# A change to a kernel

A Trainium2 kernel in Tile for eight cores. Each change is traced through the code before it is run; then its result is given, and at the end why.

## The reference

~~~python
import numpy as np
import jax
import jax.numpy as jnp
def _softmax(x, axis=-1):
    return jax.nn.softmax(x, axis=axis)
def _gelu(x):
    return jax.nn.gelu(x, approximate=True)
def _silu(x):
    return jax.nn.silu(x)
def _sigmoid(x):
    return jax.nn.sigmoid(x)
def _layernorm(x, axis=-1, eps=1e-05):
    m = jnp.mean(x, axis=axis, keepdims=True)
    v = jnp.var(x, axis=axis, keepdims=True)
    return (x - m) / jnp.sqrt(v + eps)
def _scatter_add(tgt, idx, src, axis=0):
    return tgt.at[idx].add(src)
def _segment_sum(src, seg, n):
    return jax.ops.segment_sum(src, seg, n)
kernel_name = 'mk_adj_resnorm_d2_adj_r2_957858'
def setup_float32(seed: int=0):
    np.random.seed(seed)
    _w = jnp.asarray
    def _rec_inputs():
        import jax
        import jax.numpy as jnp
        _gk = jax.random.key(0)
        x = -0.000125 + 0.9999 * jax.random.normal(jax.random.fold_in(_gk, 1), (16, 512, 512), jnp.float32)
        _a = jax.random.bernoulli(jax.random.fold_in(_gk, 2), 0.00390625, (16, 512, 512))
        _a = jnp.logical_or(_a, jnp.swapaxes(_a, -1, -2))
        _a = jnp.logical_or(_a, jnp.eye(512, dtype=bool))
        _af = _a.astype(jnp.float32)
        _af = _af * jax.random.uniform(jax.random.fold_in(_gk, 3), (16, 512, 512), jnp.float32, 0.05, 0.999994)
        adj = _af
        return (x, adj)
    x, adj = _rec_inputs()
    def _L0_gnn_setup():
        import jax, jax.numpy as jnp
        import numpy as np
        B, N, H, E = (64, 256, 512, 4)
        BN_EPS = 1e-05
        key = jax.random.key(0)
        ks = jax.random.split(key, 6)
        x = jax.random.normal(ks[0], (B, N, H), dtype=jnp.float32)
        adj = jax.random.uniform(ks[1], (B, N, N), dtype=jnp.float32)
        stdv = 1.0 / np.sqrt(H)
        expert_w = jax.random.uniform(ks[2], (E, H, H), minval=-stdv, maxval=stdv, dtype=jnp.float32)
        r_std = 1.0 / np.sqrt(H)
        router_w = jax.random.uniform(ks[3], (H, E), minval=-r_std, maxval=r_std, dtype=jnp.float32)
        router_b = jax.random.uniform(ks[4], (E,), minval=-r_std, maxval=r_std, dtype=jnp.float32)
        bn_gamma = jnp.ones((E, H), dtype=jnp.float32)
        bn_beta = jnp.zeros((E, H), dtype=jnp.float32)
        return {'x': x, 'adj': adj, 'router_w': router_w, 'router_b': router_b, 'expert_w': expert_w, 'bn_gamma': bn_gamma, 'bn_beta': bn_beta}
    _L0_gnn_all = _L0_gnn_setup()
    _L0_gnn_in = {k: v for k, v in _L0_gnn_all.items() if k in ('router_w', 'router_b', 'expert_w', 'bn_gamma', 'bn_beta')}
    del _L0_gnn_all
    def _L1_gnn_setup():
        import jax, jax.numpy as jnp
        import numpy as np
        NUM_HEADS = 16
        key = jax.random.key(0)
        ks = jax.random.split(key, 7)
        B, N, D = (16, 256, 512)
        return {'x': jax.random.normal(ks[0], (B, N, D), dtype=jnp.float32), 'spatial_encoding': jax.random.normal(ks[1], (B, N, N), dtype=jnp.float32), 'edge_encoding': jax.random.normal(ks[2], (B, N, N), dtype=jnp.float32), 'Wq': jax.random.normal(ks[3], (D, D), dtype=jnp.float32) * D ** (-0.5), 'Wk': jax.random.normal(ks[4], (D, D), dtype=jnp.float32) * D ** (-0.5), 'Wv': jax.random.normal(ks[5], (D, D), dtype=jnp.float32) * D ** (-0.5), 'Wo': jax.random.normal(ks[6], (D, D), dtype=jnp.float32) * D ** (-0.5)}
    _L1_gnn_all = _L1_gnn_setup()
    _L1_gnn_in = {k: v for k, v in _L1_gnn_all.items() if k in ('Wq', 'Wk', 'Wv', 'Wo')}
    del _L1_gnn_all
    return {'x': x, 'adj': adj, 'L0_gnn_router_w': _L0_gnn_in['router_w'], 'L0_gnn_router_b': _L0_gnn_in['router_b'], 'L0_gnn_expert_w': _L0_gnn_in['expert_w'], 'L0_gnn_bn_gamma': _L0_gnn_in['bn_gamma'], 'L0_gnn_bn_beta': _L0_gnn_in['bn_beta'], 'L1_gnn_Wq': _L1_gnn_in['Wq'], 'L1_gnn_Wk': _L1_gnn_in['Wk'], 'L1_gnn_Wv': _L1_gnn_in['Wv'], 'L1_gnn_Wo': _L1_gnn_in['Wo']}
def reference_float32(x, adj, L0_gnn_router_w, L0_gnn_router_b, L0_gnn_expert_w, L0_gnn_bn_gamma, L0_gnn_bn_beta, L1_gnn_Wq, L1_gnn_Wk, L1_gnn_Wv, L1_gnn_Wo):
    import jax
    import jax.numpy as jnp
    def _L0_gnn_ref(x, adj, router_w, router_b, expert_w, bn_gamma, bn_beta):
        import jax, jax.numpy as jnp
        import numpy as np
        B, N, H, E = (64, 256, 512, 4)
        BN_EPS = 1e-05
        scores = x.mean(axis=1) @ router_w + router_b
        top1 = jnp.argmax(scores, axis=-1)
        n_exp = expert_w.shape[0]
        W = expert_w[top1]
        support = jnp.einsum('bnh,bhk->bnk', x, W)
        out = jnp.einsum('bnm,bmk->bnk', adj, support)
        s = jax.ops.segment_sum(out.sum(axis=1), top1, num_segments=n_exp)
        ss = jax.ops.segment_sum((out * out).sum(axis=1), top1, num_segments=n_exp)
        cnt = jax.ops.segment_sum(jnp.ones_like(top1, dtype=out.dtype), top1, num_segments=n_exp) * out.shape[1]
        cnt = jnp.maximum(cnt, 1.0)[:, None]
        mean = s / cnt
        var = ss / cnt - mean * mean
        m = mean[top1][:, None, :]
        inv = jax.lax.rsqrt(var[top1][:, None, :] + BN_EPS)
        y = (out - m) * inv * bn_gamma[top1][:, None, :] + bn_beta[top1][:, None, :]
        return jax.nn.relu(y)
    def _L1_gnn_ref(x, spatial_encoding, edge_encoding, Wq, Wk, Wv, Wo):
        import jax, jax.numpy as jnp
        import numpy as np
        NUM_HEADS = 16
        B, N, D = x.shape
        H = NUM_HEADS
        hd = D // H
        scale = D ** (-0.5)
        def split_heads(t):
            return t.reshape(B, N, H, hd).transpose(0, 2, 1, 3)
        q = split_heads(x @ Wq.T)
        k = split_heads(x @ Wk.T)
        v = split_heads(x @ Wv.T)
        bias = (spatial_encoding + edge_encoding)[:, None]
        a = jnp.einsum('bhnd,bhmd->bhnm', q, k) * scale + bias
        row_nonzero = jnp.any(a != 0, axis=-1, keepdims=True)
        a = jnp.where(row_nonzero, a, -jnp.inf)
        p = jax.nn.softmax(a, axis=-1)
        p = jnp.where(jnp.isnan(p), 0.0, p)
        o = jnp.einsum('bhnm,bhmd->bhnd', p, v)
        o = o.transpose(0, 2, 1, 3).reshape(B, N, D)
        return o @ Wo.T
    x = _layernorm(x + _L0_gnn_ref(x, adj, L0_gnn_router_w, L0_gnn_router_b, L0_gnn_expert_w, L0_gnn_bn_gamma, L0_gnn_bn_beta), axis=-1)
    x = _layernorm(x + _L1_gnn_ref(x, adj, adj, L1_gnn_Wq, L1_gnn_Wk, L1_gnn_Wv, L1_gnn_Wo), axis=-1)
    return x
_drawn_inputs = setup_float32
def setup_float32(seed=0):
    import zlib
    import numpy as np
    out = dict(_drawn_inputs(seed))
    spreads = {'L0_gnn_bn_gamma': (1.0, 0.2), 'L0_gnn_bn_beta': (0.0, 0.1)}
    factors = {'L1_gnn_Wq': 3.478, 'L1_gnn_Wk': 3.484}
    for name, (base, spread) in spreads.items():
        noise = np.random.default_rng([zlib.crc32(name.encode()), seed]).standard_normal(out[name].shape)
        drawn = base * np.exp(spread * noise) if base else spread * noise
        out[name] = jnp.asarray(drawn.astype(out[name].dtype))
    for name, factor in factors.items():
        out[name] = (out[name] * factor).astype(out[name].dtype)
    return out
def setup_inputs():
    return {k: jnp.asarray(v).astype(jnp.bfloat16) for k, v in setup_float32(0).items()}
def reference(**inputs):
    out = reference_float32(**{k: v.astype(jnp.float32) for k, v in inputs.items()})
    return jax.tree.map(lambda v: v.astype(jnp.bfloat16), out)
~~~

## The kernel

This version passes the check below. Parts that the changes do not touch are left out, as marked.

~~~python
import contextlib
from collections import deque
import numpy as np
import concourse.bass as bass
from concourse import mybir
from concourse.kernels.custom_comms.operand import get_peer_info
from concourse.libnrt import ArmIdentity
F32 = mybir.dt.float32
BF16 = mybir.dt.bfloat16
I32 = mybir.dt.int32
AF = mybir.ActivationFunctionType
ALU = mybir.AluOpType
AX = mybir.AxisListType
PE = mybir.EngineType.PE
POOL = mybir.EngineType.Pool
ACT = mybir.EngineType.Activation
DVE = mybir.EngineType.DVE
SP = mybir.EngineType.SP
NB = 2
N = 512
D = 512
T = 4
NE = 4
NH = 16
HD = 32
BN_EPS = 1e-5
LN_EPS = 1e-5
LMID = 10.0
LDEV = 50.0
NG = 2 * T + 2
ADJ2 = 36.0
QK = 64.0
G_QK = 24
GROUPS = [list(range(8))]
def input_shard_spec():
    return {
        "x": (("core_a", "core_b", "hbm"), None, None),
        "adj": (("core_a", "core_b", "hbm"), None, None),
    }
def kernel(tc, ins, outs):
    nc = tc.nc
    x, adj, out = ins["x"], ins["adj"], outs[0]
    pid = nc.sync.partition_id()
    ident_np = np.eye(128, dtype=np.float32)
    sel_np = np.zeros((128, 16), np.float32)
    for p in range(128):
        sel_np[p, p % 8] = 1.0
    sel_np[0:8, 8] = 1.0
    sel_np[8:16, 9] = 1.0
    sel_np[:, 10:14] = np.arange(4)[None, :]
    ident_d = nc.inline_tensor(ident_np, "ident_f32")
    sel_d = nc.inline_tensor(sel_np, "sel_f32")
    pa_of = {}
    for k in range(128):
        a = ArmIdentity(k, n=128)
        pa_of[a.logical] = a.pa
    with contextlib.ExitStack() as st:
        cp = st.enter_context(tc.sbuf_pool(name="const", bufs=1))
        wp = st.enter_context(tc.sbuf_pool(name="work", bufs=1))
        pp = st.enter_context(tc.sbuf_pool(name="probs", bufs=2))
        sp = st.enter_context(tc.sbuf_pool(name="small", bufs=2))
        ps = st.enter_context(tc.psum_pool(name="ps", bufs=5))
        po = st.enter_context(tc.psum_pool(name="po", bufs=2))
        pf = st.enter_context(tc.psum_pool(name="pf", bufs=1))
        def bank(dt=F32):
            return ps.tile([128, 512 if dt == F32 else 1024], dt, name="s", tag="s")
        def olbank(dt=F32):
            return po.tile([128, 512 if dt == F32 else 1024], dt, name="ol", tag="ol")
        def fbank():
            return pf.tile([128, 512], F32, name="f", tag="f")
        ms = contextlib.ExitStack()
        st.enter_context(ms)
        ms.enter_context(tc.manual_schedule(engines={PE, ACT, DVE, SP}))
        nc.scalar.preload_act_table_set("natural_log_exp_and_others")
        xn = [wp.tile([128, T, D], BF16, name=f"xn{b}", tag=f"A{b}") for b in range(NB)]
        an = [wp.tile([128, T, N], BF16, name=f"an{b}", tag=f"B{b}") for b in range(NB)]
        identf = cp.tile([128, 128], F32, name="identf")
        self32 = cp.tile([128, 16], F32, name="self32")
        rwb = cp.tile([128, T, NE], BF16, name="rwb")
        rbb = cp.tile([128, NE], BF16, name="rbb")
        gb = cp.tile([32, 128], BF16, name="gb")
        wraw = {}
        def load_w(w):
            wraw[w] = wp.tile([128, T, D], BF16, name=f"raw{w}", tag=f"R{w}")
            nc.sync.dma_start(out=wraw[w][:], in_=ins[f"L1_gnn_{w}"][:, :].rearrange("(t p) h -> p t h", p=128))
        nc.scalar.dma_start(out=identf[:], in_=ident_d[:, :])
        for b in range(NB):
            xv = x[b].rearrange("(t p) d -> p t d", p=128)
            av_ = adj[b].rearrange("(t p) m -> p t m", p=128)
            for dst, src in ((an[b], av_), (xn[b], xv)):
                if b == 0:
                    for i in range(2):
                        nc.sync.dma_start(out=dst[:, 2 * i : 2 * i + 2, :], in_=src[:, 2 * i : 2 * i + 2, :])
                else:
                    nc.sync.dma_start(out=dst[:], in_=src)
        for w in ("Wq", "Wk", "Wv"):
            load_w(w)
        nc.scalar.dma_start(out=rwb[:], in_=ins["L0_gnn_router_w"][:, :].rearrange("(t p) e -> p t e", p=128))
        nc.scalar.dma_start(out=rbb[:], in_=ins["L0_gnn_router_b"][:].partition_broadcast(128))
        nc.gpsimd.dma_start(out=self32[:], in_=sel_d[:, :])
        nc.gpsimd.dma_start(out=gb[0:16, :], in_=ins["L0_gnn_bn_gamma"][:, :].rearrange("e (t k) -> (e t) k", k=128))
        nc.gpsimd.dma_start(out=gb[16:32, :], in_=ins["L0_gnn_bn_beta"][:, :].rearrange("e (t k) -> (e t) k", k=128))
        warm = cp.tile([128, 512], BF16, name="warm")
        nc.vector.memset(warm[:], 0.0)
        def warm_pe(n, mk=fbank, w=None):
            w = mk() if w is None else w
            for _ in range(n):
                nc.tensor.matmul(w[:], lhsT=warm[:, 0:128], rhs=warm[:], start=True, stop=True)
        warm_pe(6)
        ones_f = cp.tile([128, 128], F32, name="ones_f")
        nc.vector.memset(ones_f[:], 1.0)
        ones32 = cp.tile([128, 32], BF16, name="ones32")
        nc.vector.memset(ones32[:], 1.0)
        head32 = cp.tile([128, 32], BF16, name="head32")
# ... lines 115 to 117 left out
        inv_d = cp.tile([128, 1], BF16, name="inv_d")
        nc.vector.memset(inv_d[:], 1.0 / D)
        eps = cp.tile([128, 1], F32, name="eps")
        nc.vector.memset(eps[:], LN_EPS)
        identb = cp.tile([128, 128], BF16, name="identb")
        nc.vector.tensor_copy(identb[:], identf[:])
        rwf = cp.tile([128, T, NE], F32, name="rwf")
        nc.vector.tensor_copy(rwf[:], rwb[:])
        def rsqrt_ln(dst, src):
            nc.scalar.activation(dst, src, AF.Ln, bias=eps[:])
        def rsqrt_exp(dst):
            nc.scalar.activation(dst, dst, AF.Exp, scale=-0.5)
        def rsqrt_eps(dst, src):
            rsqrt_ln(dst, src)
            rsqrt_exp(dst)
        xT = [wp.tile([128, T, N], BF16, name=f"xT{b}", tag=f"X{b}") for b in range(NB)]
        aT = [wp.tile([128, T, N], BF16, name=f"aT{b}", tag=f"D{b}") for b in range(NB)]
        eT = [wp.tile([128, T, N], BF16, name=f"eT{b}") for b in range(NB)]
        oT = [wp.tile([128, T, N], BF16, name=f"oT{b}", tag=f"Z{b}") for b in range(NB)]
        tT = [wp.tile([128, T, N], BF16, name=f"tT{b}", tag=f"F{b}") for b in range(NB)]
        wsel = [wp.tile([128, T, D], BF16, name=f"wsel{b}", tag=f"C{b}") for b in range(NB)]
        ST = cp.tile([128, NB, T, 2], F32, name="ST")
        xs = cp.tile([128, NB, T], F32, name="xs")
        sc = cp.tile([1, NB, NE], F32, name="sc")
        oh1 = cp.tile([1, NB, NE], F32, name="oh1")
        oh = cp.tile([128, NB, NE], F32, name="oh")
        idx = cp.tile([1, NB], I32, name="idx")
        iota = self32[:, 10:14]
        def transpose4(src, outs_, t_outer):
            order = [(t, h) for t in range(T) for h in range(T)] if t_outer else [(t, h) for h in range(T) for t in range(T)]
            for t, h in order:
                nc.tensor.transpose(
                    outs_[h][:, t * 128 : (t + 1) * 128], src[:, t, h * 128 : (h + 1) * 128], identb[:]
                )
        def x_transpose(b):
            tps = [bank(BF16), olbank(BF16), olbank(BF16), bank(BF16)]
            transpose4(xn[b], tps, False)
            for h in range(T):
                nc.scalar.activation(xT[b][:, h, :], tps[h][:, 0:512], AF.Copy, accum_out=xs[:, b, h : h + 1])
        def adj_transpose(b):
            tps = [bank(BF16), olbank(BF16), bank(BF16), olbank(BF16)]
            transpose4(an[b], tps, b == 0)
            for m in range(T):
                if m % 2 and b == 0:
                    nc.scalar.activation(aT[b][:, m, :], tps[m][:, 0:512], AF.Copy)
                else:
                    nc.vector.tensor_copy(aT[b][:, m, :], tps[m][:, 0:512])
        def route(b):
# ... lines 166 to 173 left out
            mx = sp.tile([1, 1], F32, name="mx")
            nc.vector.tensor_reduce(mx[:], sc[:, b, :], axis=AX.X, op=ALU.max)
            pen = sp.tile([1, NE], F32, name="pen")
            nc.vector.tensor_scalar(pen[:], sc[:, b, :], mx[:], 4.0, op0=ALU.is_lt, op1=ALU.mult)
            nc.vector.tensor_tensor(pen[:], pen[:], iota[0:1, :], op=ALU.add)
            mi = sp.tile([1, 1], F32, name="mi")
# ... lines 180 to 188 left out
        def agg(b, hs=range(T), extra_dve=None):
            for h in hs:
                tps = bank()
                for m in range(T):
                    nc.tensor.matmul(
                        tps[:], lhsT=xn[b][:, m, h * 128 : (h + 1) * 128], rhs=aT[b][:, m, :],
                        start=m == 0, stop=m == T - 1,
                    )
                nc.vector.tensor_copy(tT[b][:, h, :], tps[:])
                if extra_dve:
                    extra_dve(h)
        def expert(b, extra_act=None, extra_dve=None):
            for k in range(T):
                ops = bank()
                for h in range(T):
                    nc.tensor.matmul(
# ... lines 205 to 207 left out
                bs = sp.tile([128, 6], F32, name="bs")
# ... lines 209 to 215 left out
        rsw = {w: cp.tile([128, T], F32, name=f"rs{w}") for w in ("Wq", "Wk", "Wv")}
        def row_mean(w, t):
            junk = sp.tile([128, D], BF16, name="junk")
            nc.scalar.activation(junk[:], wraw[w][:, t, :], AF.Copy, scale=1.0 / D, accum_out=rsw[w][:, t : t + 1])
        def center(w, t):
            nc.vector.tensor_scalar(wraw[w][:, t, :], wraw[w][:, t, :], rsw[w][:, t : t + 1], None, op0=ALU.subtract)
        goodp = cp.tile([128, NG], F32, name="goodp")
        lacc = cp.tile([128, 256], F32, name="lacc")
        nc.gpsimd.memset(lacc[:], 0.0)
        aq = [wp.tile([128, 7, 1, N], BF16, name=f"aq{b}", tag=["G3", "G2"][b]) for b in range(NB)]
        def adj_square(b):
            for m in range(T):
                nc.gpsimd.tensor_tensor(aq[b][:, m, 0, :], aT[b][:, m, :], aT[b][:, m, :], op=ALU.mult)
        def adj_guard():
# ... lines 230 to 238 left out
            arow = cp.tile([128, 2 * T], F32, name="arow")
# ... lines 240 to 244 left out
        def exp_adj(b):
            for h in range(2):
                nc.scalar.activation(eT[b][:, 2 * h : 2 * h + 2], aT[b][:, 2 * h : 2 * h + 2], AF.Exp, scale=2.0)
        adj_transpose(0)
        adj_square(0)
# ... lines 250 to 258 left out
        for t in range(T):
            row_mean("Wq", t)
        agg(1, range(0, 2), extra_dve=lambda h: center("Wq", h))
        route(1)
        exp_adj(1)
        agg(1, range(2, 4), extra_dve=lambda h: center("Wq", h))
        for t in range(T):
            row_mean("Wk", t)
        def gsel_compute():
# ... lines 268 to 270 left out
            for b in range(NB):
                gtmp = sp.tile([128, 2, T, NE], F32, name="gtmp")
# ... lines 273 to 279 left out
        gbT = cp.tile([128, 2, NE, T], F32, name="gbT")
        gsel = cp.tile([128, 2, NB, T], F32, name="gsel")
# ... lines 282 to 286 left out
        ohs = cp.tile([16, NE], F32, name="ohs")
        nc.vector.tensor_scalar(ohs[:], oh[0:16, 0, :], self32[0:16, 8:9], None, op0=ALU.mult)
        nc.vector.scalar_tensor_tensor(ohs[:], oh[0:16, 1, :], self32[0:16, 9:10], ohs[:], op0=ALU.mult, op1=ALU.add)
        oha = cp.tile([128, NE], F32, name="oha")
        with tc.collective(replica_groups=GROUPS, shared_outs=[oha[:]], sems=1) as cc:
            (recv,) = cc.sems
            inc = cc.remote_dma_broadcast_einops(oha[:], ohs[:], remote_sem=recv, repeat="R p f -> S (R p) f")
            cc.wait_inc(recv, inc, acquire=[oha[:]])
        expert(0, extra_act=lambda k: row_mean("Wv", k), extra_dve=lambda k: center("Wk", k))
        expert(1, extra_dve=lambda k: k < 1 and center("Wv", k))
        wT = {w: wp.tile([128, T, D], BF16, name=f"wT{w}") for w in ("Wq", "Wk", "Wv", "Wo")}
        def transpose_w(w, act=(1, 3), tiles=range(T)):
            for h in tiles:
                tp = bank(BF16)
                for t in range(T):
                    nc.tensor.transpose(tp[:, t * 128 : (t + 1) * 128], wraw[w][:, t, h * 128 : (h + 1) * 128], identb[:])
                if h in act:
                    nc.scalar.activation(wT[w][:, h, :], tp[:, 0:512], AF.Copy)
                else:
                    nc.vector.tensor_copy(wT[w][:, h, :], tp[:, 0:512])
        transpose_w("Wo", act=range(T))
        sq = cp.tile([128, NB, T], F32, name="sq")
# ... lines 309 to 312 left out
        stm = cp.tile([16, 128], F32, name="stm")
        nc.vector.tensor_copy(stm[:], sps[0:16, 0:128])
        sta = cp.tile([128, 128], F32, name="sta")
# ... lines 316 to 319 left out
        match = cp.tile([128, NB], F32, name="match")
        mtmp = cp.tile([128, NB, NE], F32, name="mtmp")
# ... lines 322 to 331 left out
        cnt = cp.tile([128, NB], F32, name="cnt")
        rcnt = cp.tile([128, NB], F32, name="rcnt")
# ... lines 334 to 336 left out
        selm = cp.tile([128, NB, 8], F32, name="selm")
# ... lines 338 to 346 left out
        m2 = cp.tile([128, NB, T], F32, name="m2")
        mean = cp.tile([128, NB, T], F32, name="mean")
# ... lines 349 to 351 left out
        av = cp.tile([128, NB, T], F32, name="av")
        bv = cp.tile([128, NB, T], F32, name="bv")
        rsqrt_eps(av[:], m2[:])
        nc.vector.tensor_tensor(av[:], av[:], gsel[:, 0], op=ALU.mult)
        nc.vector.tensor_tensor(bv[:], mean[:], av[:], op=ALU.mult)
        nc.vector.tensor_tensor(bv[:], gsel[:, 1], bv[:], op=ALU.subtract)
        adj_guard()
        warm_pe(8, bank)
        full = slice(0, D)
        chunks = [
# ... lines 362 to 364 left out
        G = []
        ob = [wp.tile([128, T, D], BF16, name=f"ob{b}", tag=["RWv", "RWo"][b]) for b in range(NB)]
        oTn = [wp.tile([128, T, N], BF16, name=f"oTn{b}", tag=["RWq", "RWk"][b]) for b in range(NB)]
        zT = [wp.tile([128, T, N], BF16, name=f"zT{b}", tag=f"F{b}") for b in range(NB)]
        zs = [wp.tile([128, T, N], BF16, name=f"zs{b}", tag=f"C{b}") for b in range(NB)]
        qT = [wp.tile([128, T, N], BF16, name=f"qT{b}", tag=f"A{b}") for b in range(NB)]
        kT = [wp.tile([128, T, N], BF16, name=f"kT{b}", tag=f"B{b}") for b in range(NB)]
        V = [wp.tile([128, T, D], BF16, name=f"V{b}", tag=f"D{b}") for b in range(NB)]
        rstd = [cp.tile([128, T], F32, name=f"rstd{b}") for b in range(NB)]
        zq = {}
        ys = {}
        def y_tile(b, k):
            y = ys[b, k] = sp.tile([128, N], BF16, name="y", bufs=4)
            nc.scalar.activation(y[:], oT[b][:, k, :], AF.Relu, scale=av[:, b, k : k + 1], bias=bv[:, b, k : k + 1])
        for b in range(NB):
            zq[b] = wp.tile([128, 7, 1, N], BF16, name=f"zq{b}", tag=["G2", "G4"][b])[:, 0:T, 0]
        def y_tile2(b, k, eng):
            y = ys[b, k] = sp.tile([128, N], BF16, name="y", bufs=4)
            eng.tensor_scalar(
                y[:], oT[b][:, k, :], av[:, b, k : k + 1], bv[:, b, k : k + 1], op0=ALU.mult, op1=ALU.add
            )
            eng.tensor_scalar_max(y[:], y[:], 0.0)
        def z_tile(b, k, eng, eng2):
            eng.tensor_tensor(zT[b][:, k, :], ys.pop((b, k))[:], xT[b][:, k, :], op=ALU.add)
            if eng2 is not None:
                eng2.tensor_tensor(zq[b][:, k, :], zT[b][:, k, :], zT[b][:, k, :], op=ALU.mult)
        def stats_mm(b, f, ks=range(T), first=True, last=True):
            for k in ks:
                for t in range(T):
                    for i, src in enumerate((zT[b], zq[b])):
                        nc.tensor.matmul(
                            f[:, 2 * t + i : 2 * t + i + 1], lhsT=src[:, k, t * 128 : (t + 1) * 128],
                            rhs=inv_d[:], start=first and k == ks[0] and t == 0 and i == 0,
                            stop=last and k == ks[-1] and t == T - 1 and i == 1,
                        )
        mzs, vzs = {}, {}
        def stats_dve(b, f):
            mz = f[:, 0 : 2 * T].rearrange("p (t i) -> p t i", i=2)
            mc = mzs[b] = cp.tile([128, T], F32, name=f"mz{b}")
            nc.vector.tensor_copy(mc[:], mz[:, :, 0])
            vz = vzs[b] = cp.tile([128, T], F32, name=f"vz{b}")
            nc.vector.tensor_tensor(vz[:], mz[:, :, 0], mc[:], op=ALU.mult)
            nc.vector.tensor_tensor(vz[:], mz[:, :, 1], vz[:], op=ALU.subtract)
        rbc = [wp.tile([128, N], F32, name=f"rbc{b}")[:] for b in range(NB)]
        ksq = wp.tile([128, T, N], BF16, name="ksq", tag="F0")
        qsq = wp.tile([128, T, N], BF16, name="qsq", tag="X0")
        qk_max = cp.tile([128, 2], F32, name="qk_max")
        late_n = slice(256, N)
        def qk_square(d, w):
            src, dst, n = (qT, qsq, late_n) if w == "Wq" else (kT, ksq, slice(0, N))
            nc.gpsimd.tensor_tensor(dst[:, d, n], src[1][:, d, n], src[1][:, d, n], op=ALU.mult)
        def qk_norms(w, f):
            src, n = (qsq, late_n) if w == "Wq" else (ksq, slice(0, N))
            warm_pe(2, w=f)
            for d in range(T):
                nc.tensor.matmul(
                    f[32 * d : 32 * d + 32, n], lhsT=head32[:], rhs=src[:, d, n], start=True, stop=True
                )
        def qk_norm_max(w, f):
            n = late_n if w == "Wq" else slice(0, N)
            i = int(w == "Wq")
            nc.vector.tensor_reduce(qk_max[:, i : i + 1], f[:, n], axis=AX.X, op=ALU.max)
        def bcast_mm(b, f):
            for t in range(T):
                nc.tensor.transpose(
                    f[:, t * 128 : (t + 1) * 128], rstd[b][:, t : t + 1].to_broadcast([128, 128]), identf[:]
                )
        def bcast_post(b, f):
            nc.vector.tensor_copy(rbc[b], f[:])
        def zscale(b):
            for k in range(T):
                nc.gpsimd.tensor_tensor(zs[b][:, k, :], zT[b][:, k, :], rbc[b], op=ALU.mult)
        def qk_mm(b, d, w, f):
            for h in range(T):
                nc.tensor.matmul(
                    f[:], lhsT=wT[w][:, h, d * 128 : (d + 1) * 128], rhs=zT[b][:, h, :], start=h == 0, stop=h == T - 1
                )
        def qk_post(b, d, w, f, rb=None, n=slice(0, N)):
            dst = qT if w == "Wq" else kT
            nc.vector.tensor_tensor(dst[b][:, d, n], f[:, n], (rbc[b] if rb is None else rb)[:, n], op=ALU.mult)
        def v_mm(b, t, f):
            for h in range(T):
                nc.tensor.matmul(
                    f[:], lhsT=zT[b][:, h, t * 128 : (t + 1) * 128], rhs=wT["Wv"][:, h, :], start=h == 0, stop=h == T - 1
                )
        def v_post(b, t, f):
            nc.vector.tensor_scalar(V[b][:, t, :], f[:], rstd[b][:, t : t + 1], None, op0=ALU.mult)
        def wo_mm(b, t, f, ds=range(T), first=True, last=True):
            for d in ds:
                nc.tensor.matmul(
                    f[:], lhsT=oTn[b][:, d, t * 128 : (t + 1) * 128], rhs=wT["Wo"][:, d, :],
                    start=first and d == ds[0], stop=False if not last else d == ds[-1],
                )
        def res_mm(b, t, f):
            for k in range(T):
                nc.tensor.matmul(
                    f[:, k * 128 : (k + 1) * 128], lhsT=zs[b][:, k, t * 128 : (t + 1) * 128], rhs=identb[:],
                    start=k == 0, stop=False,
                )
        lnv = {}
        def ln_copy(b, t, f):
            z2 = lnv[b, t] = sp.tile([128, D], BF16, name="z2", bufs=4), sp.tile([128, 3], F32, name="mvt", bufs=4)
            nc.vector.tensor_copy(z2[0][:], f[:])
        def ln_stats(b, t, src=None):
            z2, mvt = lnv[b, t]
            bs = sp.tile([128, 6], F32, name="lbs")
            nc.vector.bn_stats(bs[:], z2[:])
            nc.vector.bn_aggr(mvt[:, 0:2], bs[:])
        def ln_act(b, t):
            mvt = lnv[b, t][1]
            rsqrt_eps(mvt[:, 2:3], mvt[:, 1:2])
        def ln_out(b, t, eng, cols=slice(0, D), pop=True):
            z2, mvt = lnv.pop((b, t)) if pop else lnv[b, t]
            eng.tensor_scalar(
                ob[b][:, t, cols], z2[:, cols], mvt[:, 0:1], mvt[:, 2:3], op0=ALU.subtract, op1=ALU.mult
            )
        outv = out[:, :, :].rearrange("(r b) (t p) c -> b p r t c", b=NB, p=128)
        def root_wait(arm, which, cc, recv):
            base = arm.logical - arm.logical % 8
            total = 0
            for s in range(1, 8):
                total += get_peer_info(pa_of[base + s], pa_of[base]).peer_dma_mask.bit_count()
            cc.wait_inc(recv, total * len(which), acquire=[G[i][:] for i in which])
        def send(i, cc, recv, wait=False):
            g = G[i]
            b, t0, nt, cols = chunks[i]
            for arm in tc.SwitchCoreId([POOL], n=128):
                r = arm.logical % 8
                root = pa_of[arm.logical - r]
                if r == 0:
                    cc.wait_entry_barrier(synchronizes=[g[:]])
                    if wait:
                        root_wait(arm, [i], cc, recv)
                else:
                    info = get_peer_info(arm.pa, root)
                    dst, src = g[:, r - 1], ob[b][:, t0 : t0 + nt, cols]
                    if nt > 1:
                        dst, src = dst.rearrange("p t c -> p (t c)"), src.rearrange("p t c -> p (t c)")
                    else:
                        dst, src = dst[:, 0], src[:, 0]
                    cc.remote_dma(
                        dst, src, remote_sem=recv, pid=info.peer_pid, routing_id=info.peer_routing_id,
                        dma_engine_mask=info.peer_dma_mask,
                    )
# ... lines 509 to 511 left out
        def receive(which, cc, recv):
            for arm in tc.SwitchCoreId([POOL], n=128):
                if arm.logical % 8 == 0:
                    root_wait(arm, which, cc, recv)
            store(which)
        def store(which):
            for i in which:
                b, t0, nt, cols = chunks[i]
                for t in range(nt):
                    nc.sync.dma_start(out=outv[b, :, 1:8, t0 + t, cols], in_=G[i][:, :, t], cond=pid == 0)
        plan, early, dve_jobs, act_jobs, rx_jobs = {}, {}, {}, {}, {}
        def run_pe(g):
            if g not in plan:
                warm_pe(2)
            for mm, post, mk in plan.pop(g, []):
                f = mk()
                mm(f)
                early.setdefault(g, []).append(lambda post=post, f=f: post(f, g))
        def run(jobs, g):
            for fn in jobs.pop(g, []):
                fn()
        def unit(g, mm, post, mk=fbank):
            plan.setdefault(g, []).append((mm, post, mk))
        def qk_unit(g, b, d, w, mk=fbank):
            unit(g, lambda f: qk_mm(b, d, w, f), lambda f, g: qk_post(b, d, w, f), mk)
        def v_unit(g, b, t, mk=fbank):
            unit(g, lambda f: v_mm(b, t, f), lambda f, g: v_post(b, t, f), mk)
        def act_rsqrt(g, dst, src):
            act_jobs.setdefault((g, 0), []).append(lambda: rsqrt_ln(dst, src))
            act_jobs.setdefault((g, 1), []).append(lambda: rsqrt_exp(dst))
        def wo_unit(g, b, t):
            def mm(f):
                res_mm(b, t, f)
                wo_mm(b, t, f, first=False)
            def post(f, g):
                ln_copy(b, t, f)
                if g == 30:
                    early.setdefault(g + 1, []).append(lambda: ln_stats(b, t))
                else:
                    dve_jobs.setdefault(g, []).append(lambda: ln_stats(b, t))
                mvt = lnv[b, t][1]
                act_rsqrt(g + 2, mvt[:, 2:3], mvt[:, 1:2])
                def finish():
                    ln_out(b, t, nc.vector)
                    cc = opened[0]
                    for i, (cb, t0, nt, _) in enumerate(chunks):
                        if (cb, t0 + nt - 1) == (b, t):
                            send(i, cc, cc.sems[i], wait=i == 0)
                            if i == 0:
                                rx_jobs.setdefault(g + 5, []).append(lambda: store([0]))
                                continue
                            rx_jobs.setdefault({23: 27, 26: 30}.get(g, len(groups) + (g == 30)), []).append(lambda i=i: receive([i], cc, cc.sems[i]))
                dve_jobs.setdefault(g + 2, []).append(finish)
            unit(g, mm, post)
        groups = []
        for q in range(T):
            for n0 in (0, 256):
                for m0 in (0, 2):
                    groups.append((0, n0, 256, q, range(m0, m0 + 2)))
        for n0, nw in ((0, 256), (256, 128), (384, 128)):
            for q in range(T):
                for m0 in range(0, T, 512 // nw):
                    groups.append((1, n0, nw, q, range(m0, m0 + 512 // nw)))
        pool_steps = range(18, 30)
        p2s, ols = {}, {}
        def scores(g):
            b, n0, nw, q, ms = groups[g]
            tiles = [bank() for _ in range(4)]
            for i, m in enumerate(ms):
                for j in range(4):
                    nc.tensor.matmul(
                        tiles[j][:, i * nw : (i + 1) * nw],
                        lhsT=kT[b][32 * j : 32 * j + 32, q, m * 128 : (m + 1) * 128],
                        rhs=qT[b][32 * j : 32 * j + 32, q, n0 : n0 + nw],
                        start=True, stop=True,
                    )
            return tiles
        def probs(g, tiles):
            b, n0, nw, q, ms = groups[g]
            nm = len(ms)
            p = pp.tile([128, 4, nm, nw], BF16, name="p", bufs=2)
            p2 = pp.tile([128, 4, nm, nw], BF16, name="p2", bufs=3)
            for j in range(4):
                nc.scalar.activation(
                    p[:, j], tiles[j][:].rearrange("p (a n) -> p a n", a=nm), AF.Exp, scale=float(D) ** -0.5
                )
                if j % 2:
                    shared = j == 3 and g in pool_steps
                    step = nm // 2 if shared else 2
                    for i in range(0, nm, step):
                        (nc.gpsimd if shared and i else nc.vector).tensor_tensor(
                            p2[:, j - 1 : j + 1, i : i + step], p[:, j - 1 : j + 1, i : i + step],
                            eT[b][:, ms[0] + i : ms[0] + i + step, n0 : n0 + nw]
                            .unsqueeze(1).to_broadcast([128, 2, step, nw]),
                            op=ALU.mult,
                        )
                run(act_jobs, (g, j))
                if j == 1:
                    run(early, g)
            p2s[g] = p2
        def pv(g):
            b, n0, nw, q, ms = groups[g]
            if ms[0] == 0:
                ols[b, n0, q] = olbank()
            ol = ols[b, n0, q]
            p2 = p2s.pop(g)
            for i, m in enumerate(ms):
                for j in range(4):
                    h = 4 * q + j
                    nc.tensor.matmul(
                        ol[32 * j : 32 * j + 32, 0:nw], lhsT=V[b][:, m, h * 32 : h * 32 + 32], rhs=p2[:, j, i, :],
                        start=m == 0, stop=False,
                    )
                for j in range(4):
                    nc.tensor.matmul(
                        ol[32 * j : 32 * j + 32, nw : 2 * nw], lhsT=ones32[:], rhs=p2[:, j, i, :],
                        start=False, stop=m == T - 1,
                    )
        def ends_block(g):
            return 0 <= g and groups[g][4][-1] == T - 1
        lns = {}
        def norm_ln(g):
            b, n0, nw, q, ms = groups[g]
            ol = ols[b, n0, q]
            ln = sp.tile([128, nw], F32, name="ln", bufs=4)[:]
            lns[g] = ln, sp.tile([128, nw], F32, name="lr")
            nc.scalar.activation(ln, ol[:, nw : 2 * nw], AF.Ln, scale=float(np.exp(-LMID)))
        def norm_exp(g):
            ln, lr = lns[g]
            nc.scalar.activation(lr[:], ln, AF.Exp, scale=-1.0)
        def norm_mul(g):
            b, n0, nw, q, ms = groups[g]
            ol = ols.pop((b, n0, q))
            ln, lr = lns.pop(g)
            nc.vector.scalar_tensor_tensor(
                oTn[b][:, q, n0 : n0 + nw], ol[:, 0:nw], float(np.exp(-LMID)), lr[:], op0=ALU.mult, op1=ALU.mult
            )
            if g >= G_QK:
                return
            l4 = sp.tile([128, nw], F32, name="l4", bufs=2)
            nc.gpsimd.tensor_tensor(l4[:], ln, ln, op=ALU.mult)
            nc.gpsimd.tensor_tensor(lacc[:, 0:nw], lacc[:, 0:nw], l4[:], op=ALU.add)
        flag = cp.tile([1, NG], F32, name="flag")
        flags = cp.tile([1, 8, NG], F32, name="flags")
        nbad = cp.tile([1, 1], I32, name="nbad")
        lmx = cp.tile([128, 2], F32, name="lmx")
        def flag_check():
            nc.vector.tensor_reduce(lmx[:, 0:1], lacc[:], axis=AX.X, op=ALU.max)
            nc.vector.tensor_tensor(lmx[:, 1:2], qk_max[:, 0:1], qk_max[:, 1:2], op=ALU.mult)
            nc.vector.tensor_scalar(goodp[:, NG - 2 : NG - 1], lmx[:, 0:1], LDEV**2, None, op0=ALU.is_le)
            nc.vector.tensor_scalar(goodp[:, NG - 1 : NG], lmx[:, 1:2], QK**2 * D, None, op0=ALU.is_le)
        def flag_mm(f):
            warm_pe(3, w=f)
            nc.tensor.matmul(f[0:1, 0 : NG], lhsT=ones_f[:, 0:1], rhs=goodp[:], start=True, stop=True)
        def flag_post(f):
            nc.vector.tensor_copy(flag[:], f[0:1, 0 : NG])
            flag_inc.append(flag_bcast(opened[0]))
        flag_inc = []
        def flag_bcast(cc):
            return cc.remote_dma_broadcast_einops(
                flags[:], flag[:], remote_sem=cc.sems[len(G)], repeat="R p f -> S p R f"
            )
        def flag_recv(cc, inc):
            cc.wait_inc(cc.sems[len(G)], inc, acquire=[flags[:]])
            total = sp.tile([1, 1], F32, name="total")
            nc.vector.tensor_reduce(total[:], flags[:].rearrange("p r f -> p (r f)"), axis=AX.X, op=ALU.add)
            nc.vector.tensor_scalar(nbad[:], total[:], -1.0, 8.0 * 128 * (NG), op0=ALU.mult, op1=ALU.add)
        def slow_path():
            scale = float(D) ** -0.5
            for b in range(NB):
                ad = wp.tile([128, T, N], BF16, name=f"ad{b}", tag=f"eT{b}")
                nc.sync.dma_start(out=ad[:], in_=adj[b].rearrange("(t p) m -> p t m", p=128))
                for t in range(T):
                    rows = slice(t * 128, (t + 1) * 128)
                    for q in range(T):
                        ol = olbank()
                        for j in range(4):
                            h = 4 * q + j
                            sps_ = bank()
                            nc.tensor.matmul(
                                sps_[:], lhsT=qT[b][32 * j : 32 * j + 32, q, rows], rhs=kT[b][32 * j : 32 * j + 32, q, :],
                                start=True, stop=True,
                            )
                            a = sp.tile([128, N], F32, name="slow_a", bufs=1)
                            nc.vector.scalar_tensor_tensor(
                                a[:], sps_[:], 0.5 * scale, ad[:, t, :], op0=ALU.mult, op1=ALU.add
                            )
                            mm = sp.tile([128, 4], F32, name="slow_m")
# ... lines 700 to 705 left out
                            nc.vector.tensor_scalar(mm[:, 1:2], mm[:, 0:1], -2.0, None, op0=ALU.mult)
                            nc.scalar.activation(a[:], a[:], AF.Exp, scale=2.0, bias=mm[:, 1:2], accum_out=mm[:, 3:4])
                            nc.vector.reciprocal(mm[:, 3:4], mm[:, 3:4])
                            nc.vector.tensor_tensor(mm[:, 3:4], mm[:, 3:4], mm[:, 2:3], op=ALU.mult)
                            pn = sp.tile([128, N], BF16, name="slow_p", tag="y", bufs=4)
                            nc.vector.tensor_scalar(pn[:], a[:], mm[:, 3:4], None, op0=ALU.mult)
                            pt = bank(BF16)
                            for m in range(T):
                                nc.tensor.transpose(
                                    pt[:, m * 128 : (m + 1) * 128], pn[:, m * 128 : (m + 1) * 128], identb[:]
                                )
                            pT = sp.tile([128, N], BF16, name="slow_pT", tag="junk")
# ... lines 718 to 732 left out
            with tc.collective(replica_groups=GROUPS, shared_outs=[g[:] for g in G], sems=1) as cc:
                for i in range(len(G)):
                    send(i, cc, cc.sems[0])
                receive(range(len(G)), cc, cc.sems[0])
        col = contextlib.ExitStack()
        opened = []
        for k in range(3):
            y_tile(0, k)
        y_tile2(0, 3, nc.vector)
        fk, fq, f = olbank(), olbank(), fbank()
        def square(k):
            nc.scalar.activation(zq[0][:, k, :], zT[0][:, k, :], AF.Square)
        def kq0_mm(k):
            for w, dst in (("Wk", fk), ("Wq", fq)):
                nc.tensor.matmul(dst[:], lhsT=wT[w][:, k, 0:128], rhs=zT[0][:, k, :], start=k == 3, stop=k == 2)
        z_tile(0, 3, nc.vector, nc.gpsimd)
        z_tile(0, 0, nc.vector, nc.vector)
        y_tile(1, 0)
        z_tile(0, 1, nc.vector, None)
        square(1)
        y_tile(1, 1)
        z_tile(0, 2, nc.vector, nc.vector)
        y_tile(1, 2)
        kq0_mm(3)
        kq0_mm(0)
        stats_mm(0, f, [0], last=False)
        kq0_mm(1)
        stats_mm(0, f, [3, 1], first=False, last=False)
        stats_mm(0, f, [2], first=False)
        kq0_mm(2)
        stats_dve(0, f)
        rsqrt_eps(rstd[0][:], vzs[0][:])
        fv0 = bank()
        v_mm(0, 0, fv0)
        fb = bank()
        bcast_mm(0, fb)
        fk1 = fbank()
        qk_mm(0, 1, "Wk", fk1)
        lo, hi = slice(0, 256), slice(256, 512)
        nc.scalar.activation(rbc[0][:, lo], fb[:, lo], AF.Copy)
        nc.scalar.activation(V[0][:, 0, :], fv0[:], AF.Copy, scale=rstd[0][:, 0:1])
        nc.scalar.activation(rbc[0][:, hi], fb[:, hi], AF.Copy)
        qk_post(0, 0, "Wk", fk, n=lo)
        qk_post(0, 0, "Wq", fq, n=lo)
        s0 = scores(0)
        qk_post(0, 0, "Wk", fk, n=hi)
        qk_post(0, 1, "Wk", fk1)
        early[0] = [lambda: qk_post(0, 0, "Wq", fq, n=hi)]
        y_tile2(1, 3, nc.gpsimd)
        for k in range(T):
            z_tile(1, k, nc.gpsimd, nc.gpsimd)
        zscale(0)
        def stats_post(f, g):
            stats_dve(1, f)
            act_jobs.setdefault((g + 1, 0), []).append(lambda: rsqrt_ln(rstd[1][:], vzs[1][:]))
            act_jobs.setdefault((g + 1, 1), []).append(lambda: rsqrt_exp(rstd[1][:]))
        v_unit(0, 0, 1)
        qk_unit(1, 0, 1, "Wq")
        v_unit(2, 0, 2)
        v_unit(3, 0, 3)
        qk_unit(4, 0, 2, "Wk")
        qk_unit(5, 0, 2, "Wq")
        unit(6, lambda f: stats_mm(1, f), stats_post, bank)
        qk_unit(6, 0, 3, "Wk")
        unit(8, lambda f: bcast_mm(1, f), lambda f, g: bcast_post(1, f), bank)
        qk_unit(8, 0, 3, "Wq")
        dve_jobs[9] = [lambda: zscale(1)]
        for g, t in ((7, 0), (9, 1), (18, 2), (19, 3)):
            v_unit(g, 1, t)
        for d, g in enumerate((10, 12, 14, 16)):
            for i, w in enumerate(("Wk", "Wq")):
                qk_unit(g + i, 1, d, w)
                dve_jobs.setdefault(g + i, []).append(lambda d=d, w=w: qk_square(d, w))
        for g, w in ((24, "Wk"), (25, "Wq")):
            unit(g, lambda f, w=w: qk_norms(w, f), lambda f, g, w=w: qk_norm_max(w, f))
        dve_jobs.setdefault(27, []).append(flag_check)
        unit(28, flag_mm, lambda f, g: flag_post(f))
        for g, b, t in ((20, 0, 0), (21, 0, 1), (22, 0, 2), (23, 0, 3), (26, 1, 0), (27, 1, 1), (30, 1, 2)):
            wo_unit(g, b, t)
        pv_steps = {3: (), 4: (1, 2), 19: (), 20: (17, 18)}
        last = len(groups) - 1
        for g in range(last + 1):
            if g == 10:
                for i, (_, _, nt, cols) in enumerate(chunks):
                    G.append(wp.tile([128, 7, nt, cols.stop - cols.start], BF16, name=f"G{i}"))
                cc = col.enter_context(
                    tc.collective(
                        replica_groups=GROUPS, shared_outs=[*(g_[:] for g_ in G), flags[:]], sems=len(G) + 1,
                        alternate_barrier_sems=True,
                    )
                )
                opened.append(cc)
            tiles = scores(g) if g else s0
            ended = None
            for i in pv_steps.get(g, (g - 2,) if g >= 2 else ()):
                pv(i)
                if ends_block(i):
                    ended = i
                    act_jobs.setdefault((g, 1), []).append(lambda: norm_ln(ended))
                    act_jobs.setdefault((g, 2), []).append(lambda: norm_exp(ended))
            run_pe(g)
            probs(g, tiles)
            if ended is not None:
                norm_mul(ended)
            run(dve_jobs, g)
            run(rx_jobs, g)
        pv(last - 1)
        norm_ln(last - 1)
        norm_exp(last - 1)
        run(act_jobs, (last + 1, 0))
        run(act_jobs, (last + 1, 1))
        norm_mul(last - 1)
        run(rx_jobs, last + 1)
        run(dve_jobs, last + 1)
        tail = bank()
        res_mm(1, 3, tail)
        wo_mm(1, 3, tail, ds=range(0, 1), first=False, last=False)
# ... lines 850 to 855 left out
        lnv[1, 3] = tail, sp.tile([128, 3], F32, name="mvt", bufs=4)
        ln_stats(1, 3)
        ln_act(1, 3)
        run(rx_jobs, last + 2)
        assert not plan and not early and not act_jobs and not dve_jobs and not rx_jobs
        for i in (5, 6):
            ln_out(1, 3, nc.vector, chunks[i][3], pop=False)
            send(i, cc, cc.sems[i])
        flag_recv(cc, flag_inc[0])
        for i in (5, 6):
            receive([i], cc, cc.sems[i])
        col.close()
        ms.close()
        bad = nc.values_load(nbad[:], min_val=0, max_val=8 * 128 * (NG))
        with tc.If(bad > 0, preferred_fallthrough_block=False):
            slow_path()
~~~

## The check

Each version is built for the chip and then run in the instruction-level simulator with its race detector on. The run must end, and the outputs must be finite and agree with the reference within bounds. A version can fail by a data race, a semaphore race, a deadlock, NaN or inf, wrong values, a read of memory that it has not written, or a refusal by the build. The simulator fills memory that was never written with NaN and refuses most reads of bytes that still belong to an earlier tile. Tile gives a tile its slot at its first write; tiles of one tag take their slots in the order in which the code first writes them, while other ready work may be reordered; a deadlock over slots is found when the kernel is built.

## Change 1, to the kernel above

~~~diff
--- before.py
+++ after.py
@@ -59,11 +59,12 @@
         wp = st.enter_context(tc.sbuf_pool(name="work", bufs=1))
         pp = st.enter_context(tc.sbuf_pool(name="probs", bufs=2))
         sp = st.enter_context(tc.sbuf_pool(name="small", bufs=2))
-        ps = st.enter_context(tc.psum_pool(name="ps", bufs=5))
         po = st.enter_context(tc.psum_pool(name="po", bufs=2))
         pf = st.enter_context(tc.psum_pool(name="pf", bufs=1))
+        ps_stack = st.enter_context(contextlib.ExitStack())
+        ps = [ps_stack.enter_context(tc.psum_pool(name="ps", bufs=5))]
         def bank(dt=F32):
-            return ps.tile([128, 512 if dt == F32 else 1024], dt, name="s", tag="s")
+            return ps[0].tile([128, 512 if dt == F32 else 1024], dt, name="s", tag="s")
         def olbank(dt=F32):
             return po.tile([128, 512 if dt == F32 else 1024], dt, name="ol", tag="ol")
         def fbank():
@@ -576,7 +577,8 @@
         p2s, ols = {}, {}
         def scores(g):
             b, n0, nw, q, ms = groups[g]
-            tiles = [bank() for _ in range(4)]
+            pair = ps[1].tile([128, 2, 512], F32, name="s2")
+            tiles = [pair[:, 0], pair[:, 1], bank()[:], bank()[:]]
             for i, m in enumerate(ms):
                 for j in range(4):
                     nc.tensor.matmul(
@@ -585,16 +587,18 @@
                         rhs=qT[b][32 * j : 32 * j + 32, q, n0 : n0 + nw],
                         start=True, stop=True,
                     )
-            return tiles
+            return pair[:], tiles[2], tiles[3]
         def probs(g, tiles):
             b, n0, nw, q, ms = groups[g]
             nm = len(ms)
             p = pp.tile([128, 4, nm, nw], BF16, name="p", bufs=2)
             p2 = pp.tile([128, 4, nm, nw], BF16, name="p2", bufs=3)
-            for j in range(4):
-                nc.scalar.activation(
-                    p[:, j], tiles[j][:].rearrange("p (a n) -> p a n", a=nm), AF.Exp, scale=float(D) ** -0.5
-                )
+            for e, j in enumerate((1, 2, 3)):
+                if e:
+                    dst, src = p[:, j], tiles[e].rearrange("p (a n) -> p a n", a=nm)
+                else:
+                    dst, src = p[:, 0:2].rearrange("p h a n -> p h (a n)"), tiles[0]
+                nc.scalar.activation(dst, src, AF.Exp, scale=float(D) ** -0.5)
                 if j % 2:
                     shared = j == 3 and g in pool_steps
                     step = nm // 2 if shared else 2
@@ -605,7 +609,7 @@
                             .unsqueeze(1).to_broadcast([128, 2, step, nw]),
                             op=ALU.mult,
                         )
-                run(act_jobs, (g, j))
+                run(act_jobs, (g, e))
                 if j == 1:
                     run(early, g)
             p2s[g] = p2
@@ -774,6 +778,10 @@
         nc.scalar.activation(rbc[0][:, hi], fb[:, hi], AF.Copy)
         qk_post(0, 0, "Wk", fk, n=lo)
         qk_post(0, 0, "Wq", fq, n=lo)
+        ps_stack.close()
+        ps[:] = [
+            ps_stack.enter_context(tc.psum_pool(name="ps1", bufs=3)), ps_stack.enter_context(tc.psum_pool(name="ps2", bufs=1))
+        ]
         s0 = scores(0)
         qk_post(0, 0, "Wk", fk, n=hi)
         qk_post(0, 1, "Wk", fk1)
@@ -784,8 +792,7 @@
         zscale(0)
         def stats_post(f, g):
             stats_dve(1, f)
-            act_jobs.setdefault((g + 1, 0), []).append(lambda: rsqrt_ln(rstd[1][:], vzs[1][:]))
-            act_jobs.setdefault((g + 1, 1), []).append(lambda: rsqrt_exp(rstd[1][:]))
+            act_jobs.setdefault((g + 1, 0), []).append(lambda: rsqrt_eps(rstd[1][:], vzs[1][:]))
         v_unit(0, 0, 1)
         qk_unit(1, 0, 1, "Wq")
         v_unit(2, 0, 2)
~~~

### Trace

1. The diff, hunk by hunk.
 - Pools: `ps` (5 banks, tag "s") becomes a list entry, opened after `po` and `pf` in its own `ps_stack`.
 - `scores`: four `bank()` tiles become one `pair` tile [128, 2, 512] F32 from `ps[1]`, plus two banks. It returns three access patterns.
 - `probs`: four Exp instructions become three, the first over both halves of `pair`. `act_jobs` keys change from (g, j) to (g, e).
 - Before `scores(0)`: `ps_stack.close()`, then "ps1" (3 bufs) and "ps2" (1 buf).
 - `stats_post`: Ln and Exp for `rstd[1]` both go under (g+1, 0).

2. PSUM space. Before the close: po 2 + pf 1 + ps 5 = 8 banks, each 2 KiB per partition. After it: po 2 + pf 1 + ps1 3 + ps2 1 × 4096 B (2 banks) = 8. This is exactly the 16 KiB per partition of the Trainium skill's PSUM page. The reordering puts `ps` above `po` and `pf`, so the close frees the top five banks and the new pools fit there without a hole. `ps1` takes whole banks, so `pair` starts on a bank edge.

3. Does any old `ps` tile outlive the close? The last are `fv0` and `fb`. `fb` is written by `bcast_mm(0, fb)` and read by the two `rbc[0]` copies. `fv0` is read by `nc.scalar.activation(V[0][:, 0, :], fv0[:], ...)`. All of these are traced before `ps_stack.close()`. `fk` and `fq` come from `olbank()`, and `fk1` and `f` from `fbank()`, so their later `qk_post` reads are untouched. The earlier printed banks `tps`, `ops` and `tp` are consumed inside their loops, and the bank of `warm_pe(8, bank)` is only written, before the close. Some statistics lines are left out; the printed result `av`, `bv` is finished earlier. New writes to these banks must follow the ScalarE reads; Tile tracks accesses and releases and generates the semaphores, so `scores(0)` waits for them.

4. Lifetime of the contexts. An `ExitStack` may be used again after `close()`. `bank` looks up `ps[0]` at call time, so the later `bank()` calls get ps1. On exit, ps2 closes before ps1, then pf and po, a last-in first-out order. `ms.close()` comes before that, while ps1 and ps2 stay open for `slow_path`, as `ps` did before. `slow_path` calls only `bank()` and `olbank()` in the printed lines, never `ps[1]`.

5. Matmul outputs. `pair[:, 0]` and `pair[:, 1]` are each [128, 512] fp32, 2048 B, so one bank each. With nw = 256, i = 0, 1 fill columns 0–255 and 256–511; with nw = 128, i runs to 3 and also fills 512. The four j use row tiles 0, 32, 64 and 96. Could two row tiles write one bank at once, which the Trainium skill's PSUM page calls a collision? The j = 0 and j = 1 outputs share a tile but sit in different banks, and j = 2, 3 have their own tiles. No bank is shared. A later `start=True` clears only bits, and no output accumulates, so the earlier columns keep their data.

6. The joined Exp. Source: `pair[:]`, shape [128, 2, 512]. Destination: `p[:, 0:2]` as [128, 2, nm·nw]. Group 0 has 2·256 = 512, group 16 the same, and group 31 has 4·128 = 512. The shapes agree, and p is contiguous in a and n. Is a read over two banks legal for ScalarE? The Trainium skill's advanced-details page says that trn2 allows one instruction to read several PSUM banks, and 1024 elements is under ScalarE's 4K limit for PSUM. Column order inside a half is (i, n), matching (a n).

7. Index run of `probs`. e = 0: j = 1, tuple item 0 is the pair, and the product covers `p[:, 0:2]`. e = 1: j = 2, item 1 is `tiles[2]`, destination `p[:, 2]`, no product. e = 2: j = 3, item 2 is `tiles[3]`, and the product covers `p[:, 2:4]`. Every slice of p is written before it is read.

8. Are any `act_jobs` keys lost? Registered second entries are 0 and 1 (`act_rsqrt`), 1 and 2 (`norm_ln`, `norm_exp`) and 0 (`stats_post`). The loop visits 0, 1 and 2. There are 16 + 8 + 4 + 4 = 32 groups, so last = 31. The unit at g = 30 registers step 32, which the explicit runs of (last+1, 0) and (last+1, 1) empty. `norm_exp` at (g, 2) still precedes `norm_mul`, which follows `probs`.

9. `early` now runs at e = 0, before the (g, 1) jobs. Which early job reads what a (g, 1) job writes? `v_unit(7, 1, 0)` gives `v_post` in early(7), reading `rstd[1]`. `stats_post` runs in early(6) and registers (7, 0). With the old split, Exp at (7, 1) would come after that read. The new line `rsqrt_eps(rstd[1][:], vzs[1][:])` writes the finished value at (7, 0), and `run(act_jobs, (g, e))` stands before `run(early, g)`. `bcast_mm` at step 8 comes later still. The wo statistics written at (g+2, 1) are read by `finish` in `dve_jobs`, after `probs`. The hazard is closed by the moved job.

10. Slots and deadlock. Step 0: pair, s-slots A and B. Step 1: the pair waits for the joined Exp of group 0; the banks are C and then A, released by e = 1 of group 0. Step 6: two score banks plus the `stats_mm` bank fill all three. `scores(7)` needs two of these three banks; Exp e = 1 and e = 2 of step 6 release two, and on TensorE these need only work up to `scores(6)`, already ahead. The stats bank is freed by `stats_dve` in early(6), on VectorE after the e = 0 product, which needs nothing from step 7. Step 8 behaves likewise with `bcast_post`.

11. Middle trips with delayed `pv`. At step 20, `scores(20)` waits for Exp of 19, which needs a p slot freed by the products of 17. p2 of 20 reuses that of 17, released by `pv(17)`, placed before `probs(20)`. At step 3 no `pv` runs, but p2 of 3 reuses that of 0, finished at step 2. At step 4 `pv(1)` frees the slot for p2 of 4. ScalarE's `norm_ln` at step g needs `pv(g-2)`, or at steps 4 and 20 `pv(1)` and `pv(17)`, which stands before `scores(g+1)` on TensorE. No cycle forms.

12. End. `tail = bank()` takes the third slot or one freed by group 31's Exp. `tail` stays live to the final `ln_out`, while only left-out lines 850 to 855 could ask for more. In `slow_path` the printed `sps_` and `pt` live briefly; its lines 718 to 732 are left out, so their use of three slots cannot be counted.

13. Weighing. No fault was found in the printed lines. The riskiest new access is the early read of `rstd[1]` in step 7, closed by `rsqrt_eps` under (g+1, 0). Next is the reuse of freed banks by `scores(0)`, whose ScalarE readers are all traced before the close. What remains uncertain is the left-out use of `bank()` and the pool swap under the manual schedule. The forecast is a pass.

Verdict before the run: it passes the check (chance of passing: 84 in 100).

### Result

The version passed the check.

## Why change 1 passed

A near version gave wrong values:

~~~text
AssertionError: relative error 9.165214e-02 > 2e-2
assert 0.09165214025189386 < 0.02
~~~

From that version to this one:

~~~diff
--- before.py
+++ after.py
@@ -793,6 +793,5 @@
         def stats_post(f, g):
             stats_dve(1, f)
-            act_jobs.setdefault((g + 1, 0), []).append(lambda: rsqrt_ln(rstd[1][:], vzs[1][:]))
-            act_jobs.setdefault((g + 1, 1), []).append(lambda: rsqrt_exp(rstd[1][:]))
+            act_jobs.setdefault((g + 1, 0), []).append(lambda: rsqrt_eps(rstd[1][:], vzs[1][:]))
         v_unit(0, 0, 1)
         qk_unit(1, 0, 1, "Wq")
~~~

The joined Exp leaves three passes in `probs`, and `for e, j in enumerate((1, 2, 3))` makes the first one j = 1. That pass executes `run(act_jobs, (g, e))` with e = 0 and then, since j is 1, `run(early, g)`. Jobs keyed (g, 1) therefore come after `early`. Before the change j = 0 and j = 1 had both run their jobs by then.

The tight place is group 7. `stats_post` runs in early(6). `v_unit(g, 1, t)` for (7, 0) puts `v_post(1, 0, f)`, which reads `rstd[1][:, 0:1]`, into early(7). With `rsqrt_eps(rstd[1][:], vzs[1][:])` under (7, 0), both Ln and Exp are traced before that read, and Tile orders the read behind them.

The near version kept `rsqrt_exp(rstd[1][:])` under (7, 1). The read then followed Ln alone, so `V[1][:, 0, :]` was scaled by ln(var + eps) instead of the reciprocal root. That gives finite, ordered, wrong data, matching "relative error 9.165214e-02 > 2e-2". The message names no tile, but the two versions differ only in this job. The deciding rule, that dependencies follow the traced order, comes from Tile and the code.

On a chip. No chip run of this version is shown, and a pass in the simulator leaves that open.

The trace in hindsight. The forecast was right. Step 9 decided it: it found the read of `rstd[1]` in early(7) ahead of the (7, 1) jobs, and the line that closes it. The pass settles the doubts of step 13, the pool swap and the left-out uses of `bank()`, for the build and the simulated path. Step 3 rested partly on left-out lines: the readers of `ops` are in the unprinted part of `expert`. Step 12 left lines 850 to 855 and 718 to 732 open; whether `slow_path` was executed is not shown.

To carry over. When a loop that also dispatches deferred jobs loses a pass, list for each job key what now runs before and after it, and check that every value read by an early job is fully computed by then.
